# A change to a kernel

A Trainium2 kernel in raw Bass for eight cores. Each change is traced through the code before it is run; then its result is given, and at the end why.

## The inputs

From the reference program:

~~~python
kernel_name = 'mk_decoder_preln_d2_seqx_r8_a4bdd4'
~~~

The reference program's inputs, by name, type and shape, before any split over the cores:

~~~text
x: float32 [128, 64, 128]
ctx_1024: float32 [128, 64, 128]
mask_BxSxS2_ff0: float32 [128, 64, 64]
L0_attn_Wq: float32 [128, 128]
L0_attn_bq: float32 [128]
L0_attn_Wk: float32 [128, 128]
L0_attn_bk: float32 [128]
L0_attn_Wv: float32 [128, 128]
L0_attn_bv: float32 [128]
L0_attn_Wo: float32 [128, 128]
L0_attn_bo: float32 [128]
L0_attn_phase: float32 [16, 3]
L0_attn_threshold: float32 []
L0_attn_temperature: float32 []
L0_ffn_gate_w: float32 [8, 128]
L0_ffn_gate_b: float32 [8]
L0_ffn_w1: float32 [8, 256, 128]
L0_ffn_b1: float32 [8, 256]
L0_ffn_w3: float32 [8, 256, 128]
L0_ffn_b3: float32 [8, 256]
L0_ffn_w2: float32 [8, 128, 128]
L0_ffn_b2: float32 [8, 128]
L0_ffn_sw1: float32 [256, 128]
L0_ffn_sb1: float32 [256]
L0_ffn_sw3: float32 [256, 128]
L0_ffn_sb3: float32 [256]
L0_ffn_sw2: float32 [128, 128]
L0_ffn_sb2: float32 [128]
L1_attn_basis_w: float32 [64, 128]
L1_attn_core: float32 [64, 64]
L1_attn_head_residual: float32 [16, 64, 64]
L1_attn_v_w: float32 [128, 128]
L1_attn_v_b: float32 [128]
L1_attn_o_w: float32 [128, 128]
L1_attn_o_b: float32 [128]
L1_xattn_ln_g: float32 [128]
L1_xattn_ln_b: float32 [128]
L1_xattn_cln_g: float32 [128]
L1_xattn_cln_b: float32 [128]
L1_xattn_Wq: float32 [128, 1024]
L1_xattn_Wkv: float32 [128, 128]
L1_xattn_Wout: float32 [1024, 128]
L1_xattn_W1: float32 [128, 1024]
L1_xattn_W2: float32 [512, 128]
L1_ffn_w12: float32 [8, 512, 128]
L1_ffn_w3: float32 [8, 128, 256]
L1_ffn_gate_w: float32 [8, 128]
~~~

## The kernel

This version passes the check below. Parts that the changes do not touch are left out, as marked.

~~~python
import math
from contextlib import ExitStack, contextmanager
import concourse.bass as bass
from concourse import mybir
F32 = mybir.dt.float32
F32R = mybir.dt.float32r
ALU = mybir.AluOpType
ACT = mybir.ActivationFunctionType
AX = mybir.AxisListType
CORES = 8
WHOLE_BATCH, S, D = 128, 64, 128
B = WHOLE_BATCH // CORES
TOK = B * S
P = 128
TILE = 2 * S
NT = TOK // TILE
# ... lines 17 to 33 left out
def phase(nc, name):
    taken = []
    with ExitStack() as ctx:
# ... lines 37 to 39 left out
        def sems(*parts):
            return [sem(part) for part in parts]
        def sb(part, shape, dtype=F32):
# ... lines 43 to 47 left out
        yield sb, ps, sem, sems, open_block
# ... lines 49 to 54 left out
    def then(instruction, before=False):
# ... lines 56 to 74 left out
def layer_norm(sb, sems, name, n, twice=False):
# ... lines 76 to 78 left out
    stats_done, moments_done, inverting, shift_done, power_set, apart_dve, apart_pool = sems(*(
        f"{name}_{x}" for x in ("stats_done", "moments_done", "inverting", "shift_done", "power_set", "apart_dve", "apart_pool")))
# ... lines 81 to 84 left out
    def measure(dve, rows, i):
# ... lines 86 to 89 left out
        apart(dve, apart_dve)
# ... lines 91 to 93 left out
    def invert(pool, i):
        at = slice(i * n, (i + 1) * n)
        start, then = chain_of(pool, inverting, STEPS, apart_pool)
        start(i)
        pool.wait_ge(moments_done, i + 1)
        apart(pool, apart_pool)
# ... lines 100 to 107 left out
    def invert_first(pool):
        at = slice(0, n)
        start, then = chain_of(pool, inverting, STEPS, apart_pool)
        start(0)
        pool.wait_ge(moments_done, 1)
        apart(pool, apart_pool)
# ... lines 114 to 131 left out
def first_layer(nc, io, kept, early):
    with phase(nc, "one") as (sb, ps, sem, sems, open_block):
        HP, W = H // 2, HD + 1
        E, EX, Y, R, RING, UP_RING = 8, 9, 10, 3, 5, 6
# ... lines 136 to 142 left out
        x, q_all, vblock, scored, e, bias = kept.x, early.q_all, early.vblock, early.scored, early.e, early.bias
# ... lines 144 to 175 left out
        xnT, xnT_high, xnT_low = kept.xnT, kept.xnT_high, kept.xnT_low
        LR = S
        basis, core, core_t = (kept.latent_w[:, n:n + w] for n, w in ((0, D), (D, LR), (D + LR, LR)))
        heads = kept.latent_w[:, D + 2 * LR:].rearrange("r (h s) -> r h s", s=LR)
# ... lines 180 to 183 left out
        bank = ps("bank", [P, 8, ST])
        S_BANK, PT_BANK, O_BANK, T_BANK, Q_BANK, K_BANK = 0, 2, 4, 5, 6, 7
        Y_BANK, R_BANK = Q_BANK, K_BANK
        H_BANK, EXPERT_BANK, FRONT_BANK, C_BANK = 0, 5, 7, O_BANK
        s_ps = bank[:, S_BANK:S_BANK + 2, :].rearrange("p b t -> p (b t)")
        pt_ps = bank[:, PT_BANK:PT_BANK + 2, :].rearrange("p b t -> p (b t)")
        o_ps = bank[:, O_BANK, 0:HP * 2 * W].rearrange("p (h w) -> p h w", w=W)
        norm_set_up, norm_measure, norm_invert, norm_apply, norm_invert_first, norm_shift_first = layer_norm(sb, sems, "ln", JT)
        cross_set_up, cross_measure, cross_invert, cross_apply, *_ = layer_norm(sb, sems, "cln", 1)
        expert_set_up, expert_measure, expert_invert, expert_apply, *_ = layer_norm(sb, sems, "eln", 1)
        next_set_up, next_measure, next_invert, next_apply, *_ = layer_norm(sb, sems, "nln", JT // 2)
        x_in = [sem(f"x_in{s}") for s in range(NT // JT)]
        tpms_in, project_in, down_in, moe_in, ctx_in = sems("tpms_in", "project_in", "down_in", "moe_in", "ctx_in")
        up_in = [sem(f"up_in{g}") for g in range(EX // R)]
        step, angles_done, sines, cleared = sems("step", "angles_done", "sines", "cleared")
        warm_set, warmed, bound_ready, factors_ready, mask_done, bias_ready, xn_dve = sems(
            "warm_set", "warmed", "bound_ready", "factors_ready", "mask_done", "bias_ready", "xn_dve")
        xn_ready, t_done, xnT_ready, q_done, q_ready, k_done, k_ready, v_done, values_dve, values_act, spread_dve, spread_act, \
            spread_pool, bias_scaled = sems(
                "xn_ready", "t_done", "xnT_ready", "q_done", "q_ready", "k_done", "k_ready", "v_done", "values_dve",
                "values_act", "spread_dve", "spread_act", "spread_pool", "bias_scaled")
        s_done, added_bias, topped, shifted_ready, e_ready, pt_done, pt_ready, o_done, inverted, out_ready = sems(
            "s_done", "added_bias", "topped", "shifted_ready", "e_ready", "pt_done", "pt_ready", "o_done", "inverted", "out_ready")
        wide_ready, brow_done, brow_ready, rows_biased, squared, r_ready, r_done, rT_ready, ao_done, aoT_ready, y_done, x1_ready, \
            crossed_ready, multiplied, x2_ready = sems(
                "wide_ready", "brow_done", "brow_ready", "rows_biased", "squared", "r_ready", "r_done", "rT_ready", "ao_done",
                "aoT_ready", "y_done", "x1_ready", "crossed_ready", "multiplied", "x2_ready")
        rows_ready, front_done, front_high, front_ready, front_low, logits_done, route, exped, cw_set, cw_ready, c_done, c_ready = sems(
            "rows_ready", "front_done", "front_high", "front_ready", "front_low", "logits_done", "route", "exped", "cw_set",
            "cw_ready", "c_done", "c_ready")
        up_high_ready, up_low_ready, h_done, first_ready, product_ready, gate_clamped, linear_clamped, gated_ready, hidden_ready, expert_done, weighed_ready, added = sems(
                "up_high_ready", "up_low_ready", "h_done", "first_ready", "product_ready", "gate_clamped", "linear_clamped",
                "gated_ready", "hidden_ready", "expert_done", "weighed_ready", "added")
        next_in, latent_in, latent_step, latent_done, w_high_ready, w_low_ready, next_ready, next_done, next_high, next_rows, next_low, \
# ... lines 218 to 224 stand in the diff
        BY_VECTOR = range(2, JT)
        scale = HD ** -0.5
        BODY, LATER, ADD_LATER = 11, 3, 4
        LOGITS = (BODY, BODY + 5)
        MIX = (BODY + 4, BODY + EX + 4)
        BY_DVE, BY_ACT, BY_POOL = (range(0, 2), range(2, 3), range(0, 2), range(2, 3)), \
            (range(3, 4), range(4, 5), range(3, 4), range(4, 5)), (range(5, 6), range(6, HP), range(5, 6), range(6, HP))
        COMBINE, LATENT, NEXT, ASK = 2, BODY + 9, BODY + EX + ADD_LATER, BODY + 2 * EX
        NEXT_BANK, LATENT_STEPS = FRONT_BANK, 8
        half = lambda s: slice(s * ST, (s + 1) * ST)
        tile = lambda i: slice(i * TILE, (i + 1) * TILE)
        by_head = lambda t: t.rearrange("p (h k) -> p h k", k=S)
        wide = lambda t: t[:, :, None].broadcast_to([P, JT, E])
        late = lambda tick, fn: ((tick, JT + 1, fn), (tick + JT + 2, NT - JT - 1, lambda k: fn(JT + 1 + k)))
        def values_of(s, c):
            copy = slice(c * S, (c + 1) * S)
            products = bank[copy, PT_BANK, :].rearrange("p (t g d) -> p t g d", g=HP, d=HD)
            return vblock[copy, s * B // 2:(s + 1) * B // 2, :, c * W:c * W + HD], products
        def output_of(m):
            s, ei = divmod(m, EX)
            return s * Y + ei + (ei >= BIASED)
        def outputs_with(m):
# ... lines 247 to 257 left out
        def _(sp):
# ... lines 259 to 261 left out
            sp.dma_start(project_w[:, :], io["project_w"][:, :]).then_inc(project_in, 16)
            sp.dma_start(x[:, JT:NT, :], rows[:, JT:NT, :]).then_inc(x_in[1], 16)
            sp.dma_start(kept.latent_w[:, :], io["latent_w"][:, :]).then_inc(latent_in, 16)
            for dst, src in ((r_memory[:, :], io["ctxT"][:, :]), (decay[:, :], io["decay"][:, :])):
                sp.dma_start(dst, src).then_inc(ctx_in, 16)
            for dst, src in ((gate[:, :], io["gate0_T"][:, :]), (not_first[:, :], io["not_first"][:, :]),
                             (gate_b[:, :], io["gate0_b"].partition_broadcast(P)), (up_b[:, :, :], io["up0_b"][:, :, :]),
                             (down_b[0:EX, :], io["down0_b"][:, :])):
                sp.dma_start(dst, src).then_inc(moe_in, 16)
            for g in range(EX // R):
                if g >= UP_RING // R:
                    sp.wait_ge(up_low_ready, (g + 1) * R - UP_RING)
                at = g * R % UP_RING
                sp.dma_start(up[:, at:at + R, :, :], io["up0"][:, g * R:(g + 1) * R, :, :]).then_inc(up_in[g], 16)
            for spread in (spread_dve, spread_act, spread_pool):
                sp.wait_ge(spread, 4)
            sp.dma_start(down, io["down0"][:, :, :]).then_inc(down_in, 16)
            attention_used(sp)
            sp.dma_start(kept.weights[:, :], io["second_w"][:, :]).then_inc(next_in, 16)
        @block.gpsimd
        def _(pool):
            norm_set_up(pool)
# ... lines 284 to 289 stand in the diff
                last = pool.memset(vblock[c * S:(c + 1) * S, :, :, c * W + HD:c * W + W], 1.0)
            last.then_inc(cleared, 1)
            pool.wait_ge(cleared, 2)
            pool.memset(cw[:, :, 0:1], 1 / ALPHA).then_inc(cw_set, 1)
            norm_invert_first(pool)
            norm_invert(pool, 1)
            def spread_keys(step):
                s = step // 2
                pool.wait_ge(k_ready, s + 1)
                apart(pool, apart_pool)
                for h in BY_POOL[step]:
                    last = pool.tensor_scalar(kblock[:, h, half(s)], k_all[:, half(s)], head_mask[:, h:h + 1], 0.0, ALU.mult, ALU.add)
                last.then_inc(spread_pool, 1)
            def shift(i):
                pool.wait_ge(topped, i + 1)
                apart(pool, apart_pool)
                pool.tensor_tensor(by_head(scored[:, i % 2, :]), by_head(scored[:, i % 2, :]),
                                   top[:, i % 2, :, None].broadcast_to([P, H, S]), ALU.subtract).then_inc(shifted_ready, 1)
            def bias_rows(s):
                pool.wait_ge(brow_ready, 1)
                apart(pool, apart_pool)
                pool.wait_ge(xn_ready, s + 1)
                apart(pool, apart_pool)
                if s == 0:
                    pool.wait_ge(xn_dve, 1)
                    apart(pool, apart_pool)
                rows = x[:, s * JT:(s + 1) * JT, :]
                pool.tensor_tensor(rows, rows, brow[:, None, :].broadcast_to([P, JT, D]), ALU.add).then_inc(rows_biased, 1)
            def part_rows(i):
                pool.wait_ge(front_high, i + 1)
                apart(pool, apart_pool)
                pool.wait_ge(front_ready, i + 1)
                apart(pool, apart_pool)
                pool.tensor_tensor(xnT_low[:, tile(i)], xnT[:, tile(i)], xnT_high[:, tile(i)].bitcast(F32), ALU.subtract)\
                    .then_inc(front_low, 1)
            def add(m):
                for n in outputs_with(m):
                    pool.wait_ge(weighed_ready, n + 1)
                    apart(pool, apart_pool)
# ... lines 329 to 331 left out
            sums = kept.sums[:, :].rearrange("p (h s) -> p h s", s=LR)
            mean, by_half = kept.mean[:, :], lambda hf: heads[:, hf * HP:(hf + 1) * HP, :]
# ... lines 334 to 352 left out
            at_ticks(pool, (7 + JT - 1, 1, lambda _: part_rows(JT - 1)), (6, NT, lambda i: expert_invert(pool, i)),
                     (1, 2, lambda k: spread_keys(2 + k)), (0, NT, shift),
                     (4, NT, lambda i: cross_invert(pool, i)), *late(7, lambda i: i == JT - 1 or part_rows(i)),
                     *each((3, 6), bias_rows), (BODY + ADD_LATER, 2 * EX - LAST, add), (NEXT, 2, lambda k: next_invert(pool, k)),
# ... lines 357 to 359 left out
        def _(pe):
# ... lines 361 to 376 left out
            def project(s):
                pe.wait_ge(xnT_ready, s + 1)
                wait(pe, k_ready, s)
                pe.matmul(bank[:, K_BANK, :], wk, xnT0[:, s, :], start=True, stop=True).then_inc(k_done, 1)
                wait(pe, q_ready, s)
                pe.matmul(bank[:, Q_BANK, :], wq, xnT0[:, s, :], start=True, stop=True).then_inc(q_done, 1)
                wait(pe, values_dve, s)
                wait(pe, values_act, s)
                for b in range(B // 2):
                    for c in range(2):
                        last = pe.matmul(bank[c * S:(c + 1) * S, PT_BANK, b * S:(b + 1) * S],
                                         xnT0[:, s, b * S:(b + 1) * S], by_pair(wv)[:, :, c, :], start=True, stop=True, tile_position=(0, c * S))
                last.then_inc(v_done, 1)
            def scores(i):
                if i % JT == 0:
                    s = i // JT
                    pe.wait_ge(q_ready, s + 1)
                    for spread in (spread_dve, spread_act, spread_pool):
                        pe.wait_ge(spread, 2 * (s + 1))
                if i == 0:
                    pe.wait_ge(sines, 2)
                wait(pe, added_bias, i)
                for b in range(2):
                    at = slice(i * TILE + b * S, i * TILE + (b + 1) * S)
                    for hf in range(2):
                        rows = slice(hf * S, (hf + 1) * S)
# ... lines 403 to 408 stand in the diff
                    pe.wait_ge(values_dve, 2)
                    pe.wait_ge(values_act, 2)
                wait(pe, pt_ready, i)
                for g in range(HP):
                    last = pe.transpose(pt_ps[:, g * P:(g + 1) * P], e[:, i % 2, g * P:(g + 1) * P], ident)
                last.then_inc(pt_done, 1)
            def weigh_values(i):
                pe.wait_ge(pt_ready, i + 1)
                if i == 0:
                    pe.wait_ge(cleared, 2)
                    pe.wait_ge(brow_ready, 1)
                wait(pe, out_ready, i)
                for g in range(HP):
                    for b in range(2):
                        last = pe.matmul(bank[b * S:(b + 1) * S, O_BANK, g * 2 * W:(g + 1) * 2 * W],
                                         pt[:, i % 2, g * P + b * S:g * P + (b + 1) * S], vblock[:, 2 * i + b, g, :],
                                         start=True, stop=True, tile_position=(0, b * S))
                last.then_inc(o_done, 1)
            def bias_row(_):
                pe.wait_ge(wide_ready, 1)
                pe.matmul(bank[:, O_BANK, 0:D], bv_wide[:, :], wo, start=True, stop=True).then_inc(brow_done, 1)
            def turn_context(s):
                pe.wait_ge(r_ready, s + 1)
# ... lines 432 to 454 left out
            def gate_logits(s):
                pe.wait_ge(front_ready, (s + 1) * JT)
                pe.wait_ge(moe_in, 5 * 16)
                pe.wait_ge(out_ready, NT)
                wait(pe, c_ready, s)
                for j in range(JT):
                    t = s * JT + j
                    last = pe.matmul(bank[:, C_BANK, j * E:(j + 1) * E], xnT[:, tile(t)], gate[:, :], start=True, stop=True)
                last.then_inc(logits_done, 1)
            def turn_mix(s):
                pe.wait_ge(cw_ready, s + 1)
                for j in range(JT):
                    last = pe.transpose(bank[0:EX, C_BANK, j * P:(j + 1) * P], cw[:, s * JT + j, :], ident)
                last.then_inc(c_done, 1)
            def hidden_products(m):
                s, ei = divmod(m, EX)
                if ei == 0:
                    pe.wait_ge(front_low, (s + 1) * JT)
                if s == 0:
                    pe.wait_ge(up_low_ready, ei + 1)
                if m == 0:
                    pe.wait_ge(added_bias, NT)
                    pe.wait_ge(pt_ready, NT)
                for b in range(4):
# ... lines 479 to 484 stand in the diff
                for n in outputs_with(m):
                    s, y = expert_of(n)
                    if n == 0:
                        pe.wait_ge(aoT_ready, NT)
                        pe.wait_ge(x1_ready, NT)
                        pe.wait_ge(down_in, 16)
                    wait(pe, weighed_ready, n - 1)
                    if y == EX:
                        pe.wait_ge(c_ready, s + 1)
                    else:
                        pe.wait_ge(hidden_ready, m + 1)
                    for j in range(JT):
                        at = slice(j * P, (j + 1) * P)
                        if y == EX:
                            last = pe.matmul(bank[:, EXPERT_BANK + n % 2, at], cwT[0:EX, at], down_b[0:EX, :], start=True, stop=True)
                        else:
                            last = pe.matmul(bank[:, EXPERT_BANK + n % 2, at], hidden[:, m % R, at], down[:, y, :], start=True, stop=True)
                    last.then_inc(expert_done, 1)
            def latent_products(hf):
                pe.wait_ge(latent_step, LATENT_STEPS)
                pe.wait_ge(front_high, NT)
                pe.wait_ge(front_ready, NT)
                wait(pe, w_low_ready, hf)
                pe.matmul(bank[:, NEXT_BANK, :], basis, heads[:, hf * HP:(hf + 1) * HP, :], start=True, stop=False)
                pe.matmul(bank[:, NEXT_BANK, :], basis, core[:, None, :].broadcast_to([LR, HP, LR]), start=False, stop=True).then_inc(latent_done, 1)
            def turn_next(_):
                pe.wait_ge(next_ready, 2)
                pe.wait_ge(w_low_ready, 2)
                for j in range(JT):
                    last = pe.transpose(bank[:, NEXT_BANK, j * P:(j + 1) * P], kept.xn[:, j, :], ident)
                last.then_inc(next_done, 1)
            def ask(n):
                if n == 0:
                    pe.wait_ge(next_low, 1)
                    pe.wait_ge(first_ready, 4 * EX)
                    pe.wait_ge(product_ready, 4 * EX)
                if n >= 4:
                    pe.wait_ge((ask_act, ask_dve)[n % 2], (n - 4) // 2 + 1)
# ... lines 523 to 539 stand in the diff
            def then(instruction):
                count[0] += 1
                instruction.then_inc(step, 1)
                dve.wait_ge(step, count[0])
            row = lambda t: x[:, t, :]
            def reduce_angles():
                MAGIC = 1.5 * 2.0 ** 23
                TURN_HIGH = 6.28125
                TURN_LOW = 2 * math.pi - TURN_HIGH
                dve.wait_ge(tpms_in, 16)
                then(dve.tensor_tensor(angles[:, :, :], phases, quarters[:, :, None].broadcast_to([P, 2, HH]), ALU.add))
                then(dve.tensor_scalar(turns[:, :, :], angles[:, :, :], 1 / (2 * math.pi), MAGIC, ALU.mult, ALU.add))
                then(dve.tensor_scalar(turns[:, :, :], turns[:, :, :], MAGIC, None, ALU.subtract))
                then(dve.scalar_tensor_tensor(out=angles[:, :, :], in0=turns[:, :, :], scalar=-TURN_HIGH, in1=angles[:, :, :],
                                              op0=ALU.mult, op1=ALU.add))
                then(dve.scalar_tensor_tensor(out=angles[:, :, :], in0=turns[:, :, :], scalar=-TURN_LOW, in1=angles[:, :, :],
                                              op0=ALU.mult, op1=ALU.add))
                dve.tensor_scalar(angles[:, :, :], angles[:, :, :], math.pi, -math.pi, ALU.min, ALU.max).then_inc(angles_done, 1)
            def mask_factors():
                dve.wait_ge(sines, 1)
                then(dve.tensor_tensor(pair[:, :], angles[:, 0, :], angles[:, 1, :], ALU.mult))
                dve.tensor_tensor(factors, of_key[:, None, :].broadcast_to([P, HH, S]), pair[:, :, None].broadcast_to([P, HH, S]),
# ... lines 562 to 572 left out
            def values(s):
                dve.wait_ge(cleared, 2)
                dve.wait_ge(v_done, s + 1)
                into, products = values_of(s, 0)
                dve.tensor_copy(into, products).then_inc(values_dve, 1)
# ... lines 578 to 583 left out
            def add_bias(i):
# ... lines 585 to 588 left out
                dve.tensor_tensor(scored[:, i % 2, :], s_ps, bias[:, :], ALU.add).then_inc(added_bias, 1)
                dve.wait_ge(added_bias, i + 1)
                dve.tensor_reduce(top[:, i % 2, :], by_head(scored[:, i % 2, :]), axis=AX.X, op=ALU.max).then_inc(topped, 1)
            def normalise(i):
# ... lines 593 to 595 left out
                dve.tensor_tensor(ao[:, i, :].rearrange("p (h d) -> p h d", d=HD), o_ps[:, :, 0:HD],
                                  inv[:, i % 2, :, None].broadcast_to([P, H, HD]), ALU.mult).then_inc(out_ready, 1)
# ... lines 598 to 621 left out
            start_chain, then_route = chain_of(dve, route, ROUTE, apart_dve)
            def route_scores(s):
                start_chain(s)
                dve.wait_ge(moe_in, 5 * 16)
                logits = bank[:, C_BANK, 0:JT * E].rearrange("p (j e) -> p j e", e=E)
# ... lines 627 to 629 left out
            def route_pick(s):
# ... lines 631 to 635 left out
                then_route(dve.tensor_tensor(biased[:, :, :], score[:, :, :], gate_b[:, None, :].broadcast_to([P, JT, E]), ALU.add),
# ... lines 637 to 640 left out
            def route_mix(s):
                start_chain(s, PICKED)
                second = best[:, :, 1:2].broadcast_to([P, JT, E])
# ... lines 644 to 655 left out
            def products(m):
                ei = m % EX
                for hf in range(2):
# ... lines 659 to 661 left out
                    dve.scalar_tensor_tensor(
                        out=prod[:, m % R, hf, :], in0=bank[:, H_BANK + 2 * hf + 1, :], scalar=up_b[:, ei, 2 * hf + 1:2 * hf + 2],
# ... lines 664 to 677 left out
            def latent_low(hf):
                dve.wait_ge(w_high_ready, hf + 1)
                dve.scalar_tensor_tensor(out=latent_part(kept.w_low, hf), in0=by_latent(bank[:, NEXT_BANK, :]), scalar=LR ** -0.5,
                                         in1=latent_part(kept.w_high, hf).bitcast(F32), op0=ALU.mult, op1=ALU.subtract).then_inc(w_low_ready, 1)
# ... lines 682 to 693 left out
            def queries_next(n):
                dve.wait_ge(ask_done, n + 1)
                dve.tensor_copy(kept.qT[:, n * ST:(n + 1) * ST], bank[:, H_BANK + n % 4, :]).then_inc(ask_dve, 1)
# ... lines 697 to 713 left out
            dve.tensor_copy(bv_wide[:, :], bv.broadcast_to([P, P])).then_inc(wide_ready, 1)
            values(0)
            at_ticks(dve, (4, NT, normalise), *each(LOGITS[:1], route_scores), (BODY, 2 * EX, products), (6, NT, cross), (0, NT, add_bias),
                     (0, 1, lambda _: keys(1)), (1, 1, lambda _: values(1)),
                     (BODY - 3, 3, lambda k: [part_up(UP_RING * k // 3 + n) for n in range(UP_RING // 3)]), (4, NT, residual),
# ... lines 719 to 721 left out
                     (BODY + 3, EX - UP_RING, lambda k: part_up(UP_RING + k)), *each((LATENT, LATENT + 2), latent_low, 1),
                     (NEXT, 2, measure_next), (NEXT + 3, 1, part_next), (ASK, 1, lambda _: multiply(2 * EX - 1)), (ASK, 2, lambda k: [queries_next(HP // 2 * k + n) for n in (1, 3)]),
                     (ASK + 1, LAST, lambda k: add_last(2 * Y - LAST + k)))
        @block.scalar
        def _(act):
# ... lines 727 to 745 left out
            def values(s):
                act.wait_ge(cleared, 2)
                act.wait_ge(v_done, s + 1)
                into, products = values_of(s, 1)
                act.activation(into, products, ACT.Copy).then_inc(values_act, 1)
# ... lines 751 to 767 left out
            def evacuate_weights(i):
                act.wait_ge(pt_done, i + 1)
                wait(act, o_done, i - 1)
                act.activation(pt[:, i % 2, :], pt_ps, ACT.Copy).then_inc(pt_ready, 1)
# ... lines 772 to 793 left out
            def evacuate_mix(s):
                act.wait_ge(c_done, s + 1)
                wait(act, expert_done, (s - 1) * Y + BIASED + 1)
                act.activation(cwT[0:EX, :], bank[0:EX, C_BANK, :], ACT.Copy, scale=ALPHA).then_inc(c_ready, 1)
            def body(m):
                ei = m % EX
                act.wait_ge(moe_in, 5 * 16)
                for hf in range(2):
                    act.wait_ge(h_done, 4 * m + 2 * hf + 1)
                    wait(act, product_ready, 2 * (m - R) + hf + 1)
                    act.activation(first[:, m % R, hf, :], bank[:, H_BANK + 2 * hf, :], ACT.Identity,
# ... lines 805 to 826 left out
            def latent_high(hf):
                act.wait_ge(latent_done, hf + 1)
                act.activation(latent_part(kept.w_high, hf), by_latent(bank[:, NEXT_BANK, :]), ACT.Copy, scale=LR ** -0.5).then_inc(w_high_ready, 1)
            def normalise_next(k):
                next_apply(act, lambda t: kept.xn[:, t, :], row, k, next_ready)
# ... lines 832 to 836 left out
            def queries_next(n):
                act.wait_ge(ask_done, n + 1)
                act.activation(kept.qT[:, n * ST:(n + 1) * ST], bank[:, H_BANK + n % 4, :], ACT.Copy).then_inc(ask_act, 1)
# ... lines 840 to 854 left out
            at_ticks(act, *each(LOGITS[:1], route_exponentials), (BODY, 2 * EX, body), (ASK, 1, lambda _: gate(2 * EX - 1)),
# ... lines 856 to 858 left out
                     (3, UP_RING, part_up), (BODY + 1, EX - UP_RING, lambda k: part_up(UP_RING + k)), (5, NT, normalise_cross),
                     *late(6, normalise_front), *each(LOGITS[1:], lambda _: route_exponentials(1), 1), *each(MIX, evacuate_mix),
                     (BODY + LATER, 2 * EX, weigh), *each((LATENT, LATENT + 2), latent_high), (NEXT + 1, 2, normalise_next),
                     (NEXT + 3, 1, evacuate_next), (ASK, 2, lambda k: [queries_next(HP // 2 * k + n) for n in (0, 2)]))
def second_layer(nc, io, kept):
    with phase(nc, "two") as (sb, ps, sem, sems, open_block):
        HP, W, KV, C, E = H // 2, HD + 1, 64, 4, 8
        RING, UP_RING, UP_GROUP = 3, 4, 2
        x, xn, xnT, xnT_high, xnT_low = kept.x, kept.xn, kept.xnT, kept.xnT_high, kept.xnT_low
        ident, basis_t, wv, wo, wkv, bo, bv, gain, offset, cgain, coffset = (
            kept.weights[:, sum(SECOND_W[:n]):sum(SECOND_W[:n + 1])] for n in range(len(SECOND_W)))
        bv_wide, brow, warm = sb("bv_wide", [P, P]), sb("brow", [P, D]), sb("warm", [P, 1])
        w_high, w_low = kept.w_high, kept.w_low
        query_memory = kept.qT
# ... lines 873 to 876 left out
        with ExitStack() as latent_only:
            early = lambda part, shape: latent_only.enter_context(nc.sbuf_tensor(f"two_{part}", shape, F32))
# ... lines 879 to 887 left out
        mask, wout = kept.mask, sb("wout", [P, 2, HP, D])
# ... lines 889 to 900 left out
        bank = ps("bank", [P, 8, ST])
        two_banks = lambda at: bank[:, at:at + 2, :].rearrange("p b t -> p (b t)")
        S_BANK, PT_BANK, O_BANK, T_BANK, CONTEXT_BANK, YX_BANK, FRONT_BANK = 0, 2, 4, 5, 6, 6, 7
        FEED_BANKS, DOWN_BANK, H_BANK, EXPERT_BANK, LOGIT_BANK = (2, 4, 2, 4, 0, 0, 0, 0), (4, 0), 0, 4, (5, 6)
        s_ps, pt_ps = two_banks(S_BANK), two_banks(PT_BANK)
        o_ps = bank[:, O_BANK, 0:HP * 2 * W].rearrange("p (h w) -> p h w", w=W)
        norm_set_up, norm_measure, norm_invert, norm_apply, *_ = layer_norm(sb, sems, "ln", JT)
        cnorm_set_up, cnorm_measure, cnorm_invert, cnorm_apply, *_ = layer_norm(sb, sems, "cln", JT)
        again_set_up, again_measure, again_invert, again_apply, *_ = layer_norm(sb, sems, "xln", 1, twice=True)
        expert_set_up, expert_measure, expert_invert, expert_apply, *_ = layer_norm(sb, sems, "eln", 1)
        stored = io["stored_out"]
        causal_in, ctx_in, feed_in, wout_in, mask_in, wq_in, moe_in, down_in = sems(
            "causal_in", "ctx_in", "feed_in", "wout_in", "mask_in", "wq_in", "moe_in", "down_in")
        up_in = [sem(f"up_in{g}") for g in range(E // UP_GROUP)]
        w_parted_high, w_parted_low, cleared, warm_set, wide_ready, brow_done, brow_ready, rows_biased, \
            xn_ready, t_done, row_high, row_ready, row_low, k_done, k_ready, v_done, v_act, v_dve, q_done, q_act, q_dve = sems(
# ... lines 917 to 919 left out
        s_done, added_bias, topped, shifted_ready, e_ready, pt_done, pt_ready, o_done, inverted, out_ready, ao_done, aoT_ready, \
            y_done, x4_ready = sems(
                "s_done", "added_bias", "topped", "shifted_ready", "e_ready", "pt_done", "pt_ready", "o_done", "inverted",
                "out_ready", "ao_done", "aoT_ready", "y_done", "x4_ready")
        cn_ready, c_done, c_ready, kx_done, kx_ready, vx_done, vx_ready = sems(
            "cn_ready", "c_done", "c_ready", "kx_done", "kx_ready", "vx_done", "vx_ready")
        again_ready, front_done, front_high, front_ready, front_low, w1_high_ready, w1_low_ready, feed_done, tangents_ready, \
            gates_ready, feed_ready, down_done, x5_ready = sems(
                "again_ready", "front_done", "front_high", "front_ready", "front_low", "w1_high_ready", "w1_low_ready",
                "feed_done", "tangents_ready", "gates_ready", "feed_ready", "down_done", "x5_ready")
        sx_done, masked, topx, shiftx_ready, ex_ready, summed, invertx, share_ready, ptx_done, ptx_ready, ox_done, \
            oT_ready, yx_done, x6_ready = sems(
                "sx_done", "masked", "topx", "shiftx_ready", "ex_ready", "summed", "invertx", "share_ready", "ptx_done",
                "ptx_ready", "ox_done", "oT_ready", "yx_done", "x6_ready")
        rows_ready, last_done, last_high, last_ready, last_low, logits_done, route, exped, cw_ready, up_high_ready, \
            up_low_ready, h_done, first_ready, hidden_ready, expert_done, added = sems(
                "rows_ready", "last_done", "last_high", "last_ready", "last_low", "logits_done", "route", "exped", "cw_ready",
                "up_high_ready", "up_low_ready", "h_done", "first_ready", "hidden_ready", "expert_done", "added")
        apart_pool, apart_dve = sems("apart_pool", "apart_dve")
# ... lines 939 to 941 left out
        WIDE, BODY, LATER = 11, 22, 2
        ASK = (((2, range(0, 4)), (3, range(4, HP))), ((8, range(HP, HP + 2)), (9, range(HP + 2, HP + 4)), (10, range(HP + 4, 2 * HP))),
# ... lines 944 to 946 left out
        LOGITS = (BODY + 1, BODY + 5)
# ... lines 948 to 952 left out
        wide = lambda t: t[:, :, None].broadcast_to([P, H, S])
        both_copies = [(c, slice(c * S, (c + 1) * S)) for c in range(2)]
        rows_of_half = lambda s: x[:, s * JT:(s + 1) * JT, :]
        def values_of(s, c):
            copy = slice(c * S, (c + 1) * S)
            products = bank[copy, PT_BANK, :].rearrange("p (t g d) -> p t g d", g=HP, d=HD)
# ... lines 959 to 973 left out
        def asks(fn, chosen=slice(None), later=0):
            return [[(tick + later, 1, lambda _, steps=steps: [fn(n) for n in steps[chosen]]) for tick, steps in ticks] for ticks in ASK]
# ... lines 976 to 987 left out
        def early_used(eng):
            for used in (s_done, added_bias, o_done):
# ... lines 990 to 1015 left out
        def _(pool):
            def clear(into, value=0.0):
                count[0] += 1
                pool.memset(into, value).then_inc(cleared, 1)
                pool.wait_ge(cleared, count[0])
            count = [0]
# ... lines 1022 to 1029 left out
            def shift(i):
                pool.wait_ge(topped, i + 1)
                apart(pool, apart_pool)
                pool.tensor_tensor(by_head(scored[:, i % 2, :]), by_head(scored[:, i % 2, :]), wide(top[:, i % 2, :]),
                                   ALU.subtract).then_inc(shifted_ready, 1)
            def bias_rows(s):
                pool.wait_ge(brow_ready, 1)
                apart(pool, apart_pool)
                if s == 1:
                    pool.wait_ge(xn_ready, 1)
                    apart(pool, apart_pool)
                pool.tensor_tensor(rows_of_half(s), rows_of_half(s), brow[:, None, :].broadcast_to([P, JT, D]), ALU.add)\
                    .then_inc(rows_biased, 1)
            def part_front(i, high, ready, low):
                pool.wait_ge(high, i + 1)
                apart(pool, apart_pool)
                pool.wait_ge(ready, i + 1)
                apart(pool, apart_pool)
                pool.tensor_tensor(xnT_low[:, tile(i)], xnT[:, tile(i)], xnT_high[:, tile(i)].bitcast(F32), ALU.subtract).then_inc(low, 1)
            part_last = lambda i: part_front(i, last_high, last_ready, last_low)
            def shift_wide(i):
                pool.wait_ge(topx, i + 1)
                apart(pool, apart_pool)
                pool.tensor_tensor(by_head(scored[:, i % 2, :]), by_head(scored[:, i % 2, :]), wide(top[:, i % 2, :]),
                                   ALU.subtract).then_inc(shiftx_ready, 1)
            def share(i):
                pool.wait_ge(invertx, i + 1)
                apart(pool, apart_pool)
# ... lines 1058 to 1065 left out
        def _(pe):
# ... lines 1067 to 1077 left out
            def project_values(s):
# ... lines 1079 to 1081 left out
                for b in range(B // 2):
                    at = slice(s * ST + b * S, s * ST + (b + 1) * S)
                    for c, copy in both_copies:
                        last = pe.matmul(bank[copy, PT_BANK, b * S:(b + 1) * S], xnT[:, at], by_pair(wv)[:, :, c, :],
                                         start=True, stop=True, tile_position=(0, c * S))
                last.then_inc(v_done, 1)
            def ask(n):
                if n < HP:
                    pe.wait_ge(row_low, 1)
                else:
                    pe.wait_ge(front_low, (JT // 2, JT)[n % HP // 4] if n < 2 * HP else NT)
                if n == HP:
                    pe.wait_ge(w_parted_low, 1)
                    pe.wait_ge(added_bias, NT)
                if n == HP + 4:
                    pe.wait_ge(pt_ready, NT)
                if n == 2 * HP:
                    pe.wait_ge(vx_ready, 2)
                    pe.wait_ge(front_high, NT)
                    pe.wait_ge(front_ready, NT)
                before = [k for k in range(n // HP * HP, n) if ASK_BANKS[k] == ASK_BANKS[n]]
                if before:
                    pe.wait_ge((q_act, q_dve)[before[-1] % 2], before[-1] // 2 + 1)
                for g, at, columns in query_of(n)[3]:
                    last = product_of_parts(pe, bank[:, ASK_BANKS[n], columns], (w_high[:, g, :], w_low[:, g, :]),
                                            (xnT_high[:, at], xnT_low[:, at]))
                last.then_inc(q_done, 1)
            def scores(i):
# ... lines 1110 to 1112 left out
                wait(pe, added_bias, i)
                quarters(pe, i, keys_all).then_inc(s_done, 1)
            def turn_weights(i):
# ... lines 1116 to 1119 left out
                wait(pe, pt_ready, i)
# ... lines 1121 to 1123 left out
            def weigh_values(i):
                pe.wait_ge(pt_ready, i + 1)
# ... lines 1126 to 1155 left out
            def context_keys(s):
                pe.wait_ge(c_ready, s + 1)
# ... lines 1158 to 1214 left out
            def weigh_wide(i):
# ... lines 1216 to 1221 left out
                for b, tokens in both_copies:
                    for c, rows in both_copies:
                        into = (c + b) % 2 * S
                        last = pe.matmul(bank[into:into + S, O_BANK + b, :], context_v[rows, 2 * i + b, :], ptx[rows, i % 2, :, tokens],
                                         start=True, stop=True, tile_position=(c * S, into))
# ... lines 1227 to 1252 left out
            def hidden_products(m):
# ... lines 1254 to 1261 left out
                for b in range(4):
# ... lines 1263 to 1265 left out
                    product_of_parts(pe, bank[:, H_BANK + b, :], (up_high[:, ei, b, :], up_low[:, ei, b, :]),
# ... lines 1267 to 1283 left out
            at_ticks(pe, (0, NT, scores), (WIDE, NT, scores_wide), (1, 1, lambda _: project_keys(1)),
                     (1, 1, lambda _: project_values(1)), (0, 1, turn_rows), *asks(ask)[0], (2, 1, bias_row),
                     (WIDE + 3, NT, turn_wide), (WIDE + 4, NT, weigh_wide), (BODY, 2 * E, hidden_products),
# ... lines 1287 to 1289 left out
                     *each(CONTEXT, context_values, 2), *asks(ask)[1], *feeds(feed_forward, (0, 1, 2, 4, 6)),
                     (WIDE + 5, NT, project_wide), *each(DOWN, feed_down), *asks(ask)[2], *feeds(feed_forward, (3, 5, 7)),
                     *each(LOGITS, gate_logits), (BODY + LATER, 2 * E, outputs))
        @block.vector
        def _(dve):
# ... lines 1295 to 1303 left out
            def values(s):
                dve.wait_ge(v_done, s + 1)
                into, products = values_of(s, 0)
                dve.tensor_copy(into, products).then_inc(v_dve, 1)
            def queries(n):
# ... lines 1309 to 1311 left out
                into, products, scale, _ = query_of(n)
                dve.tensor_scalar(into, products, scale, None, ALU.mult).then_inc(q_dve, 1)
            def add_bias(i):
# ... lines 1315 to 1318 left out
                dve.tensor_tensor(scored[:, i % 2, :], s_ps, causal[:, :], ALU.add).then_inc(added_bias, 1)
                dve.wait_ge(added_bias, i + 1)
                dve.tensor_reduce(top[:, i % 2, :], by_head(scored[:, i % 2, :]), axis=AX.X, op=ALU.max).then_inc(topped, 1)
            def normalise(i):
# ... lines 1323 to 1325 left out
                dve.tensor_tensor(ao[:, i, :].rearrange("p (h d) -> p h d", d=HD), o_ps[:, :, 0:HD],
                                  inv[:, i % 2, :, None].broadcast_to([P, H, HD]), ALU.mult).then_inc(out_ready, 1)
# ... lines 1328 to 1362 left out
            def mask_scores(i):
# ... lines 1364 to 1368 left out
                dve.tensor_tensor(by_head(scored[:, i % 2, :]), by_head(s_ps), mask[:, i, None, :].broadcast_to([P, H, S]), ALU.add)\
# ... lines 1370 to 1393 left out
            start_chain, then_route = chain_of(dve, route, ROUTE, apart_dve)
            def route_scores(s):
# ... lines 1396 to 1404 left out
                then_route(dve.scalar_tensor_tensor(out=shifted[:, :, :], in0=biased[:, :, :], scalar=2.0,
                                                    in1=both[:, :, :].broadcast_to([P, JT, E]), op0=ALU.mult, op1=ALU.subtract))
            def route_pick(s):
                start_chain(s, EXP_INPUT)
                second = best[:, :, 1:2].broadcast_to([P, JT, E])
# ... lines 1410 to 1414 left out
                then_route(dve.tensor_tensor(rank[:, :, :], rank[:, :, :], above_n[:, :, None].broadcast_to([P, JT, E]), ALU.add))
# ... lines 1416 to 1422 left out
            def products(m):
                for hf in range(2):
# ... lines 1425 to 1427 left out
                    dve.tensor_tensor(hidden[:, m % RING, hf, :], bank[:, H_BANK + 2 * hf + 1, :], first[:, m % RING, hf, :], ALU.mult)\
# ... lines 1429 to 1443 left out
            dve.tensor_copy(bv_wide[:, :], bv.broadcast_to([P, P])).then_inc(wide_ready, 1)
            at_ticks(dve, (4, NT - 1, normalise), *asks(queries, BY_DVE, 1)[1][:2], (WIDE + 6, NT, residual_wide), (WIDE + 2, NT, sums),
# ... lines 1446 to 1448 left out
                     *asks(queries, BY_DVE)[2], *feeds(feed_forward), (BODY, 2 * E, products),
                     (DOWN[0], 1, lambda _: add_feed(0)), (9, 1, part_w1), *each(LOGITS, route_scores),
                     *each(LOGITS, route_pick, 2), (BODY + LATER + 1, 2 * E, add), (BODY - 3, E, part_up))
        @block.scalar
        def _(act):
# ... lines 1454 to 1474 left out
            def values(s):
                act.wait_ge(v_done, s + 1)
                into, products = values_of(s, 1)
                act.activation(into, products, ACT.Copy).then_inc(v_act, 1)
            def queries(n):
# ... lines 1480 to 1482 left out
                into, products, scale, _ = query_of(n)
                act.activation(into, products, ACT.Copy, scale=scale).then_inc(q_act, 1)
# ... lines 1485 to 1488 left out
            def evacuate_weights(i):
                act.wait_ge(pt_done, i + 1)
                wait(act, o_done, i - 1)
                act.activation(pt[:, i % 2, :], pt_ps, ACT.Copy).then_inc(pt_ready, 1)
# ... lines 1493 to 1495 left out
            def evacuate_context(s):
                act.wait_ge(c_done, s + 1)
                act.activation(cnT[:, half(s)], bank[:, CONTEXT_BANK, :], ACT.Identity, bias=coffset, scale=cgain).then_inc(c_ready, 1)
# ... lines 1499 to 1554 left out
            def body(m):
                for hf in range(2):
# ... lines 1557 to 1560 left out
                    act.activation(first[:, m % RING, hf, :], bank[:, H_BANK + 2 * hf, :], ACT.Silu).then_inc(first_ready, 1)
            act.wait_ge(warm_set, 1)
            act.activation(warm[:, :], warm[:, :], ACT.Exp)
            keys(0)
            normalise()
            at_ticks(act, (BODY, 2 * E, body), (BODY, 1, lambda _: normalise_last(JT)), *each(CONTEXT, evacuate_context, 1),
                     *each(CONTEXT, context_keys, 2), *each(CONTEXT, context_values, 3), (1, 1, lambda _: keys(1)),
                     (0, 2, values), (0, 1, evacuate_rows), (WIDE + 1, NT, exponentials_wide), *asks(queries, BY_ACT)[0],
                     (4, NT, evacuate_outputs), (2, NT, evacuate_weights), (1, NT, exponentials), (WIDE + 3, NT, evacuate_wide),
                     (6, NT, front), (WIDE + 7, NT, last_front), *asks(queries, BY_ACT)[2], *feeds(tangents),
                     (4, 1, part_weights), (6, 1, part_w1), (WIDE + 4, NT, outputs_wide), (5, NT, normalise_again),
                     (WIDE + 6, JT, normalise_last), (WIDE + 7 + JT, JT - 1, lambda k: normalise_last(JT + 1 + k)),
                     *each(LOGITS, route_exponentials, 1), (BODY - 3, E, part_up), *asks(queries, BY_ACT)[1])
SECOND_W = (P, S, D, D, 2 * S, D, 1, 1, 1, 1, 1)
class Buffers:
    pass
def build(nc, io):
    io["stored_out"] = [nc.alloc_semaphore(name=f"out_stored{u}") for u in range(2)]
    with ExitStack() as whole:
        def keep(part, shape, dtype=F32):
            return whole.enter_context(nc.sbuf_tensor(f"kept_{part}", shape, dtype))
        kept, early = Buffers(), Buffers()
        kept.x, kept.xnT = keep("x", [P, NT, D]), keep("xnT", [P, TOK])
        kept.xnT_high, kept.xnT_low = (keep(n, [P, TOK], F32R) for n in ("xnT_high", "xnT_low"))
        kept.latent_w, kept.mean, kept.sums = (keep(n, [S, w]) for n, w in (("latent_w", D + 2 * S + H * S), ("mean", S), ("sums", H * S // 2)))
        with ExitStack() as attention:
            def take(part, shape):
                return attention.enter_context(nc.sbuf_tensor(f"early_{part}", shape, F32))
            early.q_all, early.vblock = take("q_all", [P, TOK]), take("vblock", [P, B, H // 2, 2 * (HD + 1)])
            early.scored, early.e, early.bias = take("scored", [P, 2, HK]), take("e", [P, 2, HK]), take("bias", [P, HK])
            early.pt_memory, early.angle_memory = take("pt_memory", [P, 2 * HK]), take("angle_memory", [P, 2 * TOK])
# ... lines 1592 to 1597 stand in the diff
def constants():
    import numpy as np
    f = np.float32
    token = np.arange(TILE) % S
    turn = np.arange(S) / S * (2.0 * math.pi)
    sin, cos, sin_half, cos_half = np.sin(turn), np.cos(turn), np.sin(turn / 2), np.cos(turn / 2)
    waves = [(sin, cos, "c0", "c1"), (-sin, sin, "c0", "s1"), (cos, cos, "s0", "c1"), (-cos, sin, "s0", "s1")]
    for of_key, name in ((sin, "c1"), (cos, "s1")):
        waves += [(cos_half, of_key * cos_half, name, "c2"), (-sin_half, of_key * sin_half, name, "c2"),
                  (-sin_half, of_key * cos_half, name, "s2"), (-cos_half, of_key * sin_half, name, "s2")]
    for of_query, name in ((cos, "c0"), (-sin, "s0")):
        waves += [(sin_half * of_query, cos_half, name, "c2"), (cos_half * of_query, sin_half, name, "c2"),
                  (cos_half * of_query, cos_half, name, "s2"), (-sin_half * of_query, sin_half, name, "s2")]
    term = np.zeros((S, 2 * S), f)
    term[:len(waves)] = [np.concatenate([of_query, of_key]) for of_query, of_key, *_ in waves]
    which = np.full((S, 2), -1)
    which[:len(waves)] = [[int(n[1]) for n in names] for *_, names in ((w[0], w[1], w[2:]) for w in waves)]
    quarter = np.zeros((S, 2), f)
    quarter[:len(waves)] = [[math.pi / 2 if n[0] == "c" else 0.0 for n in w[2:]] for w in waves]
    head = np.arange(P)[:, None] // HD % (H // 2) == np.arange(H // 2)[None, :]
    seen = token[:, None] >= np.arange(S)[None, :]
    decay = np.where(np.arange(ST) % S == 0, 0.0, 0.9).astype(f)
    first_expert = np.where(np.arange(JT * 8) % 8 == 0, 0.0, 1.0).astype(f)
    return {
# ... lines 1622 to 1626 left out
        "decay": np.broadcast_to(decay, (P, ST)),
        "not_first": np.broadcast_to(first_expert, (P, JT * 8)),
# ... lines 1629 to 1632 left out
def layouts(x):
# ... lines 1634 to 1640 left out
    return {
        **{n: c[n] for n in ("causal", "decay", "not_first")},
        "project_w": np.concatenate([c["ident"], g("L0_attn_Wq"), g("L0_attn_Wk"), g("L0_attn_Wv"), g("L0_attn_Wo"),
                                     col(g("L0_attn_bq")), col(g("L0_attn_bk")), col(g("L0_attn_bv")), c["head_mask"],
                                     np.broadcast_to(g("L0_attn_bo"), (P, D)),
                                     *(np.broadcast_to(g(n).reshape(1, 1), (P, 1)) for n in ("L0_attn_threshold", "L0_attn_temperature"))], 1),
# ... lines 1647 to 1653 left out
        "second_w": np.concatenate([c["ident"], g("L1_attn_basis_w").T, g("L1_attn_v_w").T, g("L1_attn_o_w").T, g("L1_xattn_Wkv"),
                                    np.broadcast_to(g("L1_attn_o_b"), (P, D)),
# ... lines 1656 to 1688 left out
~~~

## The check

Each version is built for the chip and then run in the instruction-level simulator with its race detector on. The run must end, and the outputs must be finite and agree with the reference within bounds. A version can fail by a data race, a semaphore race, a deadlock, NaN or inf, wrong values, a read of memory that it has not written, or a refusal by the build. The simulator fills memory that was never written with NaN and refuses most reads of bytes that still belong to an earlier tile. The race detector takes semaphore waits and drains, with what follows from them, as order. Queue order serves between TensorE's matmuls and transposes, except in the row-tile case below; on another engine it does not order a compute instruction's write after an earlier compute instruction's read, whatever the distance. It also counts as data races, when nothing orders them, two engines on one PSUM bank and 32-partition quadrant, reads included; two matmuls from different row tiles of one tiling mode into one bank and quadrant; and two Pool instructions in which different Q7 cores both read or both write the same 16 partitions, the cores being counted from each operand's start partition. A wait on an engine's compute instruction covers its earlier compute instructions. Most reads of SBUF or PSUM bytes last written under another tensor's name are refused, padding included.

## Change 1, to the kernel above

~~~diff
--- before.py
+++ after.py
@@ -218,7 +218,7 @@
             ask_done, ask_act, ask_dve = sems(
                 "next_in", "latent_in", "latent_step", "latent_done", "w_high_ready", "w_low_ready", "next_ready", "next_done", "next_high",
                 "next_rows", "next_low", "ask_done", "ask_act", "ask_dve")
-        apart_pool, apart_dve = sems("apart_pool", "apart_dve")
+        apart_pool, apart_dve, idle_set = sems("apart_pool", "apart_dve", "idle_set")
         block = open_block()
         BIASED, LAST = 7, 2
         ROUTE, EXP_INPUT, PICKED = 12, 2, 7
@@ -284,6 +284,7 @@
             cross_set_up(pool)
             expert_set_up(pool)
             next_set_up(pool)
+            pool.memset(kept.idle[:, :], 1.0).then_inc(idle_set, 1)
             pool.memset(vblock[:, :, :, :], 0.0).then_inc(cleared, 1)
             pool.wait_ge(cleared, 1)
             for c in range(2):
@@ -403,6 +404,15 @@
                         last = pe.matmul(s_ps[b * S:(b + 1) * S, hf * ST:(hf + 1) * ST], q_all[rows, at],
                                          kblock[rows, :, at], start=True, stop=True, tile_position=(hf * S, b * S))
                 last.then_inc(s_done, 1)
+            def stay_busy(into, count):
+                for _ in range(count):
+                    pe.matmul(bank[:, into, :], kept.idle[:, :], kept.idle[:, None, :].broadcast_to([P, 4, P]), start=True, stop=True)
+            def busy_before_turn(i):
+                pe.wait_ge(pt_ready, i)
+                stay_busy(PT_BANK, 3 if i < 5 else 4)
+            def busy_after_scores(_):
+                pe.wait_ge(added_bias, NT)
+                stay_busy(S_BANK, 4)
             def turn_weights(i):
                 pe.wait_ge(e_ready, i + 1)
                 if i == 0:
@@ -479,6 +489,8 @@
                     if b % 2 == 0:
                         wait(pe, first_ready, 2 * m + b // 2 - 1)
                         wait(pe, product_ready, 2 * m + b // 2 - 1)
+                    if m < 4 and b == 2:
+                        stay_busy(H_BANK + b, 3)
                     product_of_parts(pe, bank[:, H_BANK + b, :], (up_high[:, ei, b, :], up_low[:, ei, b, :]),
                                      (xnT_high[:, half(s)], xnT_low[:, half(s)])).then_inc(h_done, 1)
             def outputs(m):
@@ -523,17 +535,21 @@
                 product_of_parts(pe, bank[:, H_BANK + n % 4, :], (kept.w_high[:, n, :], kept.w_low[:, n, :]),
                                  (xnT_high[:, half(0)], xnT_low[:, half(0)])).then_inc(ask_done, 1)
             mask_sums()
+            pe.wait_ge(idle_set, 1)
             pe.wait_ge(project_in, 16)
             turn_rows(0)
             project(0)
             turn_rows(1)
             at_ticks(pe, (0, NT, scores), (0, 1, lambda _: project(1)), (0, 1, bias_row), *each(LOGITS[:1], gate_logits),
                      (BODY, 2 * EX, hidden_products),
+                     (3, NT - 1, lambda k: busy_before_turn(k + 1)),
                      (4, JT, turn_outputs), (2, NT, turn_weights), (4 + JT, JT, lambda k: turn_outputs(JT + k)),
                      (4, NT, project_outputs), (3, NT, weigh_values), *late(7, turn_front), (2, 2, turn_context),
                      *each(LOGITS[1:], lambda _: gate_logits(1)), *each(MIX, turn_mix), *each((LATENT, LATENT + 2), latent_products),
                      (NEXT + 3, 1, turn_next), (BODY + LATER, 2 * EX, outputs),
-                     (ASK, 2, lambda k: [ask(HP // 2 * k + n) for n in range(HP // 2)]))
+                     (ASK, 2, lambda k: [ask(HP // 2 * k + n) for n in range(HP // 2)]), (NT, BODY - NT, busy_after_scores))
+            pe.wait_ge(c_ready, 2)
+            stay_busy(C_BANK, 8)
         @block.vector
         def _(dve):
             count = [0]
@@ -1592,6 +1608,7 @@
         kept.qT, kept.xn = keep("qT", [P, 2 * H // 2 * ST]), keep("xn", [P, NT, D])
         kept.w_high, kept.w_low = (keep(n, [P, H // 2, P], F32R) for n in ("w_high", "w_low"))
         kept.weights = keep("weights", [P, sum(SECOND_W)])
+        kept.idle = keep("idle", [P, P], F32R)
         kept.mask, _ = keep("mask", [P, NT, S]), keep("rest_of_attention", [P, S])
         first_layer(nc, io, kept, early)
         second_layer(nc, io, kept)
~~~

### Trace

**Step 1. The hunks.**
- Semaphore `idle_set` is added to phase one.
- A Pool `memset(kept.idle, 1.0)` goes in before the vblock memset and increments `idle_set`.
- PE helpers `stay_busy`, `busy_before_turn` (bank 2) and `busy_after_scores` (bank 0) are added.
- `hidden_products` issues three idle matmuls into bank 2 when `m < 4 and b == 2`.
- PE waits for `idle_set`; `at_ticks` gains two entries; the tail waits `c_ready` 2 and writes bank 4 eight times.
- `build` allocates `kept.idle`, [128,128] F32R, between `kept.weights` and `kept.mask`.

**Step 2. Are the idle matmuls legal?** B = 16, TOK = 1024, TILE = 128, NT = 8. A free size of `[P, 4, P]` is 512 columns, and `bank[:, into, :]` is one bank of 512 fp32. `latent_products` has the same form, a 3-D moving operand over a flat bank. The Trainium skill's PSUM page limits one matmul output to one 2 KiB bank, which holds here. Both operands are F32R in SBUF, and each matmul has `start=True, stop=True`. Shapes close.

**Step 3. Does `busy_before_turn` trample bank 2 while ACT reads it?** The entry sits at ticks 3 to 9, k = 0..6, with i = k+1 = 1..7. `turn_weights(i)` runs at tick 2+i, and the new entry is listed before it.
- i = 1: `pe.wait_ge(pt_ready, 1)`, so `evacuate_weights(0)` has read both banks.
- i = 4: waits 4, three matmuls.
- i = 7: waits 7, four matmuls.

The value products in bank 2 were read before `turn_weights(0)`, which has `pe.wait_ge(values_dve, 2)` and `values_act, 2`. The transposes then overwrite bank 2 in TensorE order. The wait asks for no more than `wait(pe, pt_ready, i)` already there, so a cycle is unlikely.

**Step 4. `busy_after_scores`.** NT = 8 and BODY = 11 give ticks 8, 9 and 10. Scores 7 was issued at tick 7, and `added_bias` reaches 8 without anything from PE beyond it. S_BANK 0 is then free, since the add is its reader. `hidden_products(0)` later overwrites bank 0. No conflict.

**Step 5. `hidden_products`.** At b = 2 and m = 0, `pt_ready` NT has been waited for. At m = 3 the waits are `first_ready` 6 and `product_ready` 6, which are the last reads of banks 2 and 3 for m = 2. The three extra writes follow these waits and precede the real `start` product. It holds.

**Step 6. The tail.** `c_ready` 2 comes from `evacuate_mix(1)`, the last read of C_BANK = 4 among the printed lines. The eight matmuls carry no semaphore. In phase two another engine touches bank 4 after a later PE increment, and that covers PE's earlier instructions. No fault is visible.

**Step 7. Where does `kept.idle` live?** The allocation stack must be added up. `s_ps` spans two banks and is added to `bias` of width HK, so HK = 1024. With S = 64, H = 16 and HD = 8. The `attention` stack closes before `keep("qT", ...)`, so the following kept tensors reuse its bytes. In floats per partition, relative to its start:
- q_all 0–1024
- vblock 16·8·18 = 2304, to 3328
- scored to 5376
- e to 7424
- bias to 8448
- pt_memory to 10496
- angle_memory (2·TOK = 2048) to 12544

The kept side:
- qT 2·16//2·512 = 8192
- xn to 9216
- w_high to 10240
- w_low to 11264
- weights 709 (128+64+128+128+128+128+5), to 11973
- before the change: mask 512 and rest 64, to about 12550

That ends a few floats past 12544, which confirms the overlay: `rest_of_attention` exists to carry the stack beyond the attention memory. In bytes, about 50200 against 50176.

**Step 8. What does the new tensor cover?** `kept.idle` takes roughly floats 11973–12101, which are roughly columns 1477–1605 of `early.angle_memory`. The other overlaid tensors are first written late: `attention_used(sp)` guards the `kept.weights` load, and qT, xn, w_high and w_low are written from LATENT or ASK onward. `idle` is written at the start of the Pool stream, with only norm set-ups before it and no `attention_used`. PE reads it from tick 3 through the end of the layer, across the whole attention stage.

**Step 9. Is that part of `angle_memory` really used?** The views are cut in lines left out, so their offsets cannot be named. The printed users of angle data are `angles`, `turns`, `pair` and `factors`, the last of shape [P, HH, S]. Its width is 1024 if HH is H. `xnT0`, [P, 2, 512], is another 1024-wide tensor live in this stage. A buffer of exactly 2·TOK, with filler added so that later tensors clear its end, is likely used through its second half.

**Step 10. How would it show?** The Pool memset follows only set-up work. DVE's `reduce_angles` waits for `tpms_in` and `mask_factors` for `sines`; neither printed chain waits for `idle_set` or for a Pool increment. If the bytes belong to `factors` or another start-up view, the Pool write and the DVE or DMA write are unordered: a data race on SBUF. If they belong to a tensor such as `xnT0`, written after `norm_invert`, Pool's increments may order the memset first. The PE read of `kept.idle` would then find bytes last written under another name and be refused. The other way round, ones would corrupt the live view.

**Step 11. Side places.** `idle_set` has one increment and one wait of 1. The SBUF peak grows by 512 bytes; the total cannot be formed from the printed lines.

**Step 12. Weighing.** The PSUM placements and waits hold. The fault is the placement of `kept.idle` on attention memory while it is used during attention. A data race between the unguarded start-up memset and the angle-stage writers is the likeliest first report, with a refused stale read next. A pass would need those columns to be unused, and no printed line shows that.

Verdict before the run: it fails with a data race (chance of passing: 14 in 100).

### Result

The version was refused by the build.

~~~text
AssertionError: memset: ap has dtype dt.float32r, which MEMSET cannot write (the compiler back end fails NEFF generation with NCC_IXCG864, an ISA check); memset a float32 bitcast of the access pattern instead, ap.bitcast(dt.float32), which fills it with the constant's float32 bits (a float32r matmul truncates the low 12 mantissa bits of whatever the tile holds)
  line 1703, in kernel: build(nc, io)
  line 1613, in build: first_layer(nc, io, kept, early)
  line 281, in first_layer: @block.gpsimd
  line 287, in _: pool.memset(kept.idle[:, :], 1.0).then_inc(idle_set, 1)
~~~

## Trying a fix

The build stops before any run: `pool.memset(kept.idle[:, :], 1.0)` writes a tile that `build` allocates as F32R, and MEMSET cannot write dt.float32r. The change's own memset sets this off; step 2 checked only the matmul operands. The matmuls read the tile as F32R; if the tile keeps its dtype, the memset needs a float32 view. The value 1.0 has zero low mantissa bits, so float32r truncation leaves it alone. The other printed memsets name no F32R tile. One further printed place needs care: steps 7 and 8 put `kept.idle` at roughly floats 11973 to 12101, inside `early.angle_memory`, which ends at 12544. Allocated after `rest_of_attention`, it starts a few floats past 12544, clear of the attention memory, and `kept.mask` returns to its former place. The allocated total stays the same.

~~~diff
--- before.py
+++ after.py
@@ -285,5 +285,5 @@
             expert_set_up(pool)
             next_set_up(pool)
-            pool.memset(kept.idle[:, :], 1.0).then_inc(idle_set, 1)
+            pool.memset(kept.idle[:, :].bitcast(F32), 1.0).then_inc(idle_set, 1)
             pool.memset(vblock[:, :, :, :], 0.0).then_inc(cleared, 1)
             pool.wait_ge(cleared, 1)
@@ -1609,6 +1609,6 @@
         kept.w_high, kept.w_low = (keep(n, [P, H // 2, P], F32R) for n in ("w_high", "w_low"))
         kept.weights = keep("weights", [P, sum(SECOND_W)])
+        kept.mask, _ = keep("mask", [P, NT, S]), keep("rest_of_attention", [P, S])
         kept.idle = keep("idle", [P, P], F32R)
-        kept.mask, _ = keep("mask", [P, NT, S]), keep("rest_of_attention", [P, S])
         first_layer(nc, io, kept, early)
         second_layer(nc, io, kept)
~~~

The float32 view makes the memset legal, and `idle_set` orders it before every idle matmul. The later allocation removes the likely overlap with live attention data that the build refusal hid. What remains is the 512 bytes per partition that the change adds, whose total cannot be formed from the printed lines, and the unsignalled matmuls into bank 4 at the end of phase one. The waits before the other idle matmuls cover the readers of banks 0 and 2, so a pass is likely. Chance of passing: 77 in 100.

The patched version passed the check.

The pass confirms that the float32 view cures the refusal and that bank 4 and the space total raise no fault in the check; the patched version was not run on a chip. Every idle matmul and wait stays, and the patch adds no order. The `keep` hunk was not run alone, so neither its need nor a fault in the old placement is proven. That the other memsets name no F32R tile rests partly on left-out allocations, `cw` among them.

## Why change 1 failed

The deciding rule comes from the build message: MEMSET takes no float32r output, and the dtype is judged on the access pattern it is given, not on the bytes stored. Nothing protected these lines before the change, because the kernel had no `kept.idle` and no fill of it. The bitcast meets the rule and is a cure; nothing is merely hidden. The placement on the attention memory is a separate possible fault, which the refused build never put to the test.

On a chip. The build refuses this version, so no program exists and nothing reaches a chip.

The trace in hindsight. Step 2 holds for the idle matmuls but stops short. It checked "Both operands are F32R in SBUF" for the idle matmuls and closed legality there. No step took the memset's output as an operand with its own dtype rule, although step 1 lists the instruction and step 10 discusses its ordering. The F32R in the `keep` line, set beside a bare `kept.idle[:, :]` in the memset, showed the mismatch. The printed vblock memset writes a tensor that `take` allocates as F32, so it gave no precedent for a float32r fill.

Steps 7 and 8 recount correctly to within a few floats, and the patched version does not have that placement. Whether the overlap alone would have failed was not run. Step 9's claim that those columns are in use stayed a likelihood. Step 12 is false where it calls this placement the fault and a data race the likeliest first report: the first report was the refused memset. A build refusal precedes any race, so operand legality had to be settled before that ranking.

To carry over. When a memset fills a float32r tensor, check the fill's output dtype separately from the matmul operands: the builder refuses a float32r MEMSET and accepts a float32 bitcast of the same bytes.
